# Shorter prologue, GpSimd share of the middle normalisation, split odd/even sums in the first sweep rows, folded output transpose, and spread final stores

A Trainium2 kernel in raw Bass, reviewed for correctness before it was run.

## The reference

~~~python
import numpy as np
import jax
import jax.numpy as jnp
def _softmax(x, axis=-1):
    return jax.nn.softmax(x, axis=axis)
def _gelu(x):
    return jax.nn.gelu(x, approximate=True)
def _silu(x):
    return jax.nn.silu(x)
def _sigmoid(x):
    return jax.nn.sigmoid(x)
def _layernorm(x, axis=-1, eps=1e-05):
    m = jnp.mean(x, axis=axis, keepdims=True)
    v = jnp.var(x, axis=axis, keepdims=True)
    return (x - m) / jnp.sqrt(v + eps)
def _scatter_add(tgt, idx, src, axis=0):
    return tgt.at[idx].add(src)
def _segment_sum(src, seg, n):
    return jax.ops.segment_sum(src, seg, n)
kernel_name = 'mk_adj_resnorm_d2_adj_r2_eb8da8'
def setup_inputs(seed: int=0):
    np.random.seed(seed)
    _w = jnp.asarray
    def _rec_inputs():
        import jax
        import jax.numpy as jnp
        _gk = jax.random.key(seed)
        x = 0.0001732 + 1 * jax.random.normal(jax.random.fold_in(_gk, 1), (5120, 64), jnp.float32)
        _a = jax.random.bernoulli(jax.random.fold_in(_gk, 2), 0.0015625, (5120, 5120))
        _af = _a.astype(jnp.float32)
        _af = _af * jax.random.uniform(jax.random.fold_in(_gk, 3), (5120, 5120), jnp.float32, 0.05, 0.02)
        adj = _af
        return (x, adj)
    x, adj = _rec_inputs()
    def _L0_gnn_setup():
        import jax, jax.numpy as jnp
        import numpy as np
        N_USERS = 2048
        N_ITEMS = 3072
        EMB = 64
        LN_EPS = 1e-05
        key = jax.random.key(seed)
        ks = jax.random.split(key, 10)
        N = N_USERS + N_ITEMS
        ego = jax.random.normal(ks[0], (N, EMB), jnp.float32)
        adj = (jax.random.uniform(ks[1], (N, N), jnp.float32) < 0.01).astype(jnp.float32) * 0.02
        xav = float(np.sqrt(6.0 / (EMB + EMB)))
        W_u = jax.random.uniform(ks[2], (EMB, EMB), jnp.float32, -xav, xav)
        W_i = jax.random.uniform(ks[3], (EMB, EMB), jnp.float32, -xav, xav)
        diag_u = jax.random.uniform(ks[4], (N_USERS,), jnp.float32, 0.99, 1.01)
        diag_i = jax.random.uniform(ks[5], (N_ITEMS,), jnp.float32, 0.99, 1.01)
        par_u = jax.random.uniform(ks[6], (2,), jnp.float32, 0.0, 0.99)
        par_i = jax.random.uniform(ks[7], (2,), jnp.float32, 0.0, 0.99)
        ln_gamma = jnp.ones((EMB,), jnp.float32)
        ln_beta = jnp.zeros((EMB,), jnp.float32)
        return {'ego_embeddings': ego, 'adj': adj, 'W_u': W_u, 'diag_u': diag_u, 'par_u': par_u, 'W_i': W_i, 'diag_i': diag_i, 'par_i': par_i, 'ln_gamma': ln_gamma, 'ln_beta': ln_beta}
    _L0_gnn_all = _L0_gnn_setup()
    _L0_gnn_in = {k: v for k, v in _L0_gnn_all.items() if k in ('W_u', 'diag_u', 'par_u', 'W_i', 'diag_i', 'par_i', 'ln_gamma', 'ln_beta')}
    del _L0_gnn_all
    def _L1_gnn_setup():
        import jax, jax.numpy as jnp
        import numpy as np
        N, IN_F, OUT_F, K = (8192, 64, 64, 4)
        key = jax.random.key(seed)
        k1, k2, k3 = jax.random.split(key, 3)
        x = jax.random.normal(k1, (N, IN_F), dtype=jnp.float32)
        L_scaled = jax.random.normal(k2, (N, N), dtype=jnp.float32) / np.sqrt(N)
        fan_in, fan_out = (K * IN_F, OUT_F)
        bound = np.sqrt(6.0 / (fan_in + fan_out))
        weight = jax.random.uniform(k3, (K, IN_F, OUT_F), dtype=jnp.float32, minval=-bound, maxval=bound)
        bias = jnp.zeros((OUT_F,), dtype=jnp.float32)
        return {'x': x, 'L_scaled': L_scaled, 'weight': weight, 'bias': bias}
    _L1_gnn_all = _L1_gnn_setup()
    _L1_gnn_in = {k: v for k, v in _L1_gnn_all.items() if k in ('weight', 'bias')}
    del _L1_gnn_all
    return {'x': x, 'adj': adj, 'L0_gnn_W_u': _L0_gnn_in['W_u'], 'L0_gnn_diag_u': _L0_gnn_in['diag_u'], 'L0_gnn_par_u': _L0_gnn_in['par_u'], 'L0_gnn_W_i': _L0_gnn_in['W_i'], 'L0_gnn_diag_i': _L0_gnn_in['diag_i'], 'L0_gnn_par_i': _L0_gnn_in['par_i'], 'L0_gnn_ln_gamma': _L0_gnn_in['ln_gamma'], 'L0_gnn_ln_beta': _L0_gnn_in['ln_beta'], 'L1_gnn_weight': _L1_gnn_in['weight'], 'L1_gnn_bias': _L1_gnn_in['bias']}
def reference(x, adj, L0_gnn_W_u, L0_gnn_diag_u, L0_gnn_par_u, L0_gnn_W_i, L0_gnn_diag_i, L0_gnn_par_i, L0_gnn_ln_gamma, L0_gnn_ln_beta, L1_gnn_weight, L1_gnn_bias):
    import jax
    import jax.numpy as jnp
    def _L0_gnn_ref(ego_embeddings, adj, W_u, diag_u, par_u, W_i, diag_i, par_i, ln_gamma, ln_beta):
        import jax, jax.numpy as jnp
        import numpy as np
        N_USERS = 2048
        N_ITEMS = 3072
        EMB = 64
        LN_EPS = 1e-05
        nu = diag_u.shape[0]
        res = ego_embeddings
        ego_u = ego_embeddings[:nu]
        ego_i = ego_embeddings[nu:]
        u = par_u[0] * par_u[1] * (diag_u[:, None] * ego_u @ W_u) + ego_u
        i = par_i[0] * par_i[1] * (diag_i[:, None] * ego_i @ W_i) + ego_i
        e = jnp.concatenate([u, i], axis=0)
        h = adj @ (adj.T @ e)
        mu = jnp.mean(h, axis=-1, keepdims=True)
        var = jnp.var(h, axis=-1, keepdims=True)
        out = (h - mu) * jax.lax.rsqrt(var + LN_EPS) * ln_gamma + ln_beta + res
        return out
    def _L1_gnn_ref(x, L_scaled, weight, bias):
        import jax, jax.numpy as jnp
        import numpy as np
        N, IN_F, OUT_F, K = (8192, 64, 64, 4)
        Tx_prev2 = x
        Tx_prev1 = L_scaled @ x
        out = Tx_prev2 @ weight[0]
        if K > 1:
            out = out + Tx_prev1 @ weight[1]
        for k in range(2, K):
            Tx_curr = 2.0 * (L_scaled @ Tx_prev1) - Tx_prev2
            out = out + Tx_curr @ weight[k]
            Tx_prev2, Tx_prev1 = (Tx_prev1, Tx_curr)
        return out + bias
    x = _layernorm(x + _L0_gnn_ref(x, adj, L0_gnn_W_u, L0_gnn_diag_u, L0_gnn_par_u, L0_gnn_W_i, L0_gnn_diag_i, L0_gnn_par_i, L0_gnn_ln_gamma, L0_gnn_ln_beta), axis=-1)
    x = _layernorm(x + _L1_gnn_ref(x, adj, L1_gnn_weight, L1_gnn_bias), axis=-1)
    return x
_drawn_inputs = setup_inputs
def setup_inputs(seed=0):
    import zlib
    import numpy as np
    out = dict(_drawn_inputs(seed))
    spreads = {'L0_gnn_ln_gamma': (1.0, 0.2), 'L0_gnn_ln_beta': (0.0, 0.1), 'L1_gnn_bias': (0.0, 0.1)}
    factors = {'L0_gnn_diag_u': 8.0, 'L0_gnn_W_i': 6.213, 'L0_gnn_diag_i': 8.0}
    for name, (base, spread) in spreads.items():
        noise = np.random.default_rng([zlib.crc32(name.encode()), seed]).standard_normal(out[name].shape)
        drawn = base * np.exp(spread * noise) if base else spread * noise
        out[name] = jnp.asarray(drawn.astype(out[name].dtype))
    for name, factor in factors.items():
        out[name] = (out[name] * factor).astype(out[name].dtype)
    return out
~~~

## The kernel before

This version passed the check below.

Parts that the change does not touch are left out, as marked.

~~~python
from contextlib import ExitStack
import concourse.bass as bass
from concourse import mybir
F32 = mybir.dt.float32
BF16 = mybir.dt.bfloat16
ALU = mybir.AluOpType
ACT = mybir.ActivationFunctionType
AX = mybir.AxisListType.X
P = 128
H = 64
PH = 2 * H
Q32 = 32
BANK = 512
PW = 256
PB = PW // P
NQ = P // Q32
EPS = 1e-5
RAW = 2
TURNED = 2
MORE_TURNED = 2
AT = 2
SPAN = 2
SLOTS = 4
BESIDE = 2
ACROSS = 3
DMA = 16
def resnorm_chebyshev(nc, x, adj, W_u, diag_u, par_u, W_i, diag_i, par_i, gamma, beta, weight, bias, out):
    N = adj.shape[0]
    NU = diag_u.shape[0]
    NB = N // P
    NG = N // BANK
    NJ = N // PW
    GB = BANK // P
    NS = NG // 2
    SB = 2 * GB
    UB = NU // P
    assert x.shape[1] == H and N % (2 * BANK) == 0 and NU % P == 0 and NG % 2 == 0 and NJ % 2 == 0
    assert (2 * NG) % TURNED == 0 and UB % 2 == 0
    with ExitStack() as ctx:
        def sb(name, shape, dt=F32):
            return ctx.enter_context(nc.sbuf_tensor(name, shape, dt))
        def sem(name):
            return ctx.enter_context(nc.semaphore(name))
# ... lines 44 to 100 left out
        rows = sb("rows", [P, 3, H])
        bias_column = sb("bias_column", [P, 1])
        banks = [ctx.enter_context(nc.psum_tensor(f"bank{i}", [P, BANK], F32)) for i in range(8)]
        h_bank = banks[0:NS]
        t_bank = banks[5]
        turn_bank = banks[6:8]
        sum_bank = banks[6:8]
        back_bank = banks[5]
        odd_bank = banks[4]
        pt_bank = banks[4]
        o_bank = banks[3]
        out_bank = banks[1:3]
        consts_loaded = sem("consts_loaded")
        x_loaded = sem("x_loaded")
        xq_loaded = sem("xq_loaded")
        xq_made = sem("xq_made")
        late_loaded = sem("late_loaded")
        zeroed = sem("zeroed")
        ident_made = sem("ident_made")
        diag_turned = sem("diag_turned")
        x_scaled = sem("x_scaled")
        x_turned = sem("x_turned")
        x_copied = sem("x_copied")
# ... lines 124 to 138 left out
        t_summed = sem("t_summed")
        t_copied = sem("t_copied")
        t_combined = sem("t_combined")
        t_ready = sem("t_ready")
        t_quartered = sem("t_quartered")
        h_copied = sem("h_copied")
        h_turned = sem("h_turned")
        y_copied = sem("y_copied")
        normed = sem("normed")
        dve_step = sem("dve_step")
        pool_step = sem("pool_step")
        var_made = sem("var_made")
        root_made = sem("root_made")
        w_cleared = sem("w_cleared")
        raw_loaded = [sem(f"raw_loaded{k}") for k in range(RAW)]
        pair_loaded = [sem(f"pair_loaded{k}") for k in range(SLOTS)]
        tile_turned = sem("tile_turned")
        tile_used = sem("tile_used")
        fold_cleared = sem("fold_cleared")
# ... lines 158 to 167 left out
        weights_made = sem("weights_made")
        xq_step = sem("xq_step")
        pt_turned = sem("pt_turned")
        pt_copied = sem("pt_copied")
        o_summed = sem("o_summed")
        o_copied = sem("o_copied")
        out_summed = sem("out_summed")
        out_taken = sem("out_taken")
        out_made = sem("out_made")
        out_stored = [sem(f"out_stored{k}") for k in range(2)]
        SEGS = [NS - 1 - k for k in range(NS)]
        DOWN = [NG - 1 - k for k in range(NG)]
        TILED = BESIDE
        ITEMS = TILED * PB
        T1 = TILED * NG
        assert TILED == RAW and TILED == NS - 3 and TILED * GB == 2 * ITEMS and ITEMS % AT == 0
        assert NG == 10 and SPAN == 2
        FINISH = 4
        PAIR = 2 * NG
        ROWS2_ORDER = DOWN[1:]
        ROWS3 = [0, 7, 9, 8, 1, 6, 2, 5, 4, 3]
        LOW_BANK = {0: 6, 7: 7, 9: 0, 8: 6, 1: 7, 6: 6, 2: 7, 5: 6, 4: 7, 3: 6}
        UP, DIAG, LOW = range(3)
        LAST_LOW = [(7, 3), None, (7, 2), (7, 1), (7, 0), (9, 0), (8, 3), (8, 2), (8, 1), (8, 0), (1, 0),
# ... lines 192 to 209 left out
        DIAGS = [g for kind, g, _ in late if kind == DIAG]
# ... lines 211 to 219 left out
        for j in range(NG):
            row_end[ROWS2 + j] = T2 + low_end[j] + 1
        def place1(g, c, n):
            return TURNED + g % 2 if g == c else n % TURNED
        def late_place(n):
# ... lines 225 to 243 left out
        assert all(load_of[n] < SLOTS or loads[load_of[n] - SLOTS][2] < n for n in range(len(all_tiles)))
        def free_after(u):
            return T1 + loads[u - SLOTS][2] if u >= SLOTS else (T1 - 1, None, None, None)[u]
        def load_part(queue, u, q):
            g, window, _ = loads[u]
            rows_of = adj.rearrange("(w b g i) n -> w g i b n", b=GB * NQ, g=SPAN, i=Q32)[g // SPAN][g % SPAN]
            at_column = (window * NQ + q) * SPAN * P
            queue.dma_start(pairs[u % SLOTS][Q32 * q:Q32 * (q + 1), :].rearrange("p (b n) -> p b n", b=GB * NQ),
                            rows_of[:, :, at_column:at_column + SPAN * P]).then_inc(pair_loaded[u % SLOTS], DMA)
        def by_chunk(a, width):
            return a.rearrange("p (k f) -> p k f", f=width)
        def wide(a, count):
            return a.rearrange("p (k o) -> p k o", o=1).to_broadcast([P, count, H])
        def quarter(a, g, q):
            return a.rearrange("(w q c g j) f -> w g q j c f", q=NQ, c=GB, g=SPAN, j=Q32)[g // SPAN][g % SPAN][q]
        def chunk_order(a):
            return a.rearrange("p (q c j) -> p c q j", q=NQ, j=Q32)
        def split(a):
            return a.rearrange("p (c q j) -> p c q j", q=NQ, j=Q32)
        block = ctx.enter_context(nc.Block())
        @block.sync
        def _(sp):
            sp.dma_start(diag_rows[0:UB, :], diag_u.rearrange("(b p) -> b p", p=P)).then_inc(consts_loaded, DMA)
            sp.dma_start(diag_rows[UB:NB, :], diag_i.rearrange("(b p) -> b p", p=P)).then_inc(consts_loaded, DMA)
            sp.dma_start(e[:, :, :], x.rearrange("(b p) f -> p b f", p=P)).then_inc(x_loaded, DMA)
            sp.wait_ge(w_cleared, 1)
            for k, a in enumerate((W_u, W_i)):
                for half in range(2):
                    rows_of = slice(H * half, H * (half + 1))
                    sp.dma_start(w_pair[rows_of, k, rows_of], a).then_inc(consts_loaded, DMA)
            for k, a in enumerate((par_u, par_i)):
                sp.dma_start(par[:, 2 * k:2 * k + 2], a.rearrange("(o n) -> o n", o=1).to_broadcast([P, 2]))\
                    .then_inc(consts_loaded, DMA)
            seg_rows = adj.rearrange("(s b p) c -> s p b c", p=P, b=SB)
            tile_rows = adj.rearrange("(g b i) c -> g i b c", b=BANK // Q32, i=Q32)
            def load_layer0_tile(k, last, column):
                if last is not None:
                    sp.wait_ge(tile_turned, last + 1 + RAW)
                for q in (0, 2, 1, 3):
                    sp.dma_start(raw[k][Q32 * q:Q32 * (q + 1), :].rearrange("p (b c) -> p b c", c=P),
                                 tile_rows[2 * SEGS[k] + 1][:, :, bass.ds(column + P * q, P)])\
                        .then_inc(raw_loaded[k], DMA)
            def load_panel(slot, uses, column, tiles=(), first=False):
                for k, s in enumerate(SEGS):
                    if k < TILED:
                        sp.wait_ge(seg_done, (uses * 2 + slot) * TILED + (k + 1))
                    elif not first:
                        sp.wait_ge({BESIDE: beside_made, ACROSS: across_made}.get(k, low_made), uses * 2 + (slot - 1))
                    sp.dma_start(panels[slot][:, s * SB:(s + 1) * SB, :], seg_rows[s][:, :, bass.ds(column, PW)])\
                        .then_inc(seg_loaded[slot][s], DMA)
# ... lines 294 to 302 left out
            for u in range(len(loads)):
                if u == 1:
                    sp.wait_ge(at_made, NJ * ITEMS)
                elif u == 2:
                    sp.wait_ge(at_made, NJ * ITEMS)
                    sp.wait_ge(across_made, NJ)
                    sp.wait_ge(beside_made, NJ)
                elif u == 3:
                    sp.wait_ge(beside_used, NJ + 1)
                else:
                    sp.wait_ge(tile_turned, free_after(u) + 1 + RAW)
                for q in (1, 0):
                    load_part(sp, u, q)
        @block.gpsimd
        def _(pool):
            nc.gpsimd.memset(ident[:, :], 0.0).then_inc(pool_step, 1)
            nc.gpsimd.memset(both[:, :], 0.0).then_inc(pool_step, 1)
            pool.wait_ge(pool_step, 2)
            nc.gpsimd.affine_select(out=ident[:, :], in_=ident[:, :], compare_op=ALU.not_equal, fill=1.0,
                                    base=0, pattern=[[-1, P]], channel_multiplier=1).then_inc(ident_made, 1)
            nc.gpsimd.affine_select(out=both[:, :], in_=both[:, :], compare_op=ALU.not_equal, fill=1.0,
                                    base=0, pattern=[[-1, H]], channel_multiplier=1).then_inc(pool_step, 1)
            pool.wait_ge(pool_step, 3)
            nc.gpsimd.affine_select(out=both[:, :], in_=both[:, :], compare_op=ALU.not_equal, fill=1.0,
                                    base=-H, pattern=[[-1, H]], channel_multiplier=1).then_inc(ident_made, 1)
            nc.gpsimd.memset(zeros[:, :], 0.0).then_inc(zeroed, 1)
            pool.sem_inc(beside_moved, 1)
            def move_beside(j):
                pool.wait_ge(beside_made, j)
                pool.wait_ge(beside_used, j)
                for q in range(NQ):
                    for c in range(NQ):
                        last = nc.gpsimd.tensor_copy(moved[Q32 * c:Q32 * (c + 1), :, :, Q32 * q:Q32 * (q + 1)],
                                                     beside[Q32 * q:Q32 * (q + 1), :, c, :, :])
                last.then_inc(beside_moved, 1)
                pool.wait_ge(beside_moved, j + 1)
            pool.wait_ge(zeroed, 1)
            pool.wait_ge(ident_made, 2)
            move_beside(1)
            pool.wait_ge(t_ready, 1)
            for k, a in enumerate((gamma, beta, bias)):
                pool.dma_start(rows[:, k, :], a.rearrange("(o f) -> o f", o=1).to_broadcast([P, H]))\
# ... lines 345 to 354 left out
            move_beside(NQ + 2)
            pool.wait_ge(late_loaded, DMA * 5)
            pool.wait_ge(xq_loaded, DMA * NG * NQ)
            for half in range(2):
                move_beside(NQ + 3 + half)
                part = xq[:, half * NB // 2:(half + 1) * NB // 2, :]
                nc.gpsimd.tensor_tensor(out=part, in0=part, in1=part, op=ALU.add).then_inc(pool_step, 1)
                pool.wait_ge(pool_step, 4 + half)
            for half in range(2):
                move_beside(NQ + 5 + half)
                part = xq[:, half * NB // 2:(half + 1) * NB // 2, :]
                nc.gpsimd.tensor_tensor(out=part, in0=part, in1=rows[:, 1:2, :].to_broadcast([P, NB // 2, H]),
                                        op=ALU.add).then_inc(xq_made, 1)
                pool.wait_ge(xq_made, half + 1)
            for j in range(NQ + 7, NJ + 1):
                move_beside(j)
            pool.wait_ge(tile_used, TURNED + T1)
            pool.wait_ge(spread_used, NJ + 1)
            nc.gpsimd.memset(terms[:, :, H:3 * H], 0.0).then_inc(zeroed, 1)
            for n, g in enumerate(ROWS3):
                pool.wait_ge(out_made, n + 1)
                for q in range(NQ):
                    pool.dma_start(quarter(out, g, q), by_chunk(scratch[Q32 * q:Q32 * (q + 1), 2 + n % 2, 0:GB * H], H))\
                        .then_inc(out_stored[n % 2], DMA)
            for k in range(2):
                pool.wait_ge(out_stored[k], DMA * NQ * (NG // 2))
        @block.vector
        def _(dve):
            steps = [0]
            def chain(instruction):
                steps[0] += 1
                instruction.then_inc(dve_step, 1)
                dve.wait_ge(dve_step, steps[0])
            roots = [0]
            def remove_mean(a, count):
# ... lines 390 to 393 left out
            def variance(squares_of, count):
                var = stats[:, 0, 0:count]
                chain(nc.vector.tensor_reduce(out=var, in_=squares_of, axis=AX, op=ALU.add))
                nc.vector.tensor_scalar(var, var, 1.0 / H, EPS, ALU.mult, ALU.add).then_inc(var_made, 1)
            def inverse_root(count):
                inv = stats[:, 2, 0:count]
                roots[0] += 1
                dve.wait_ge(root_made, roots[0])
                chain(nc.vector.reciprocal(inv, stats[:, 1, 0:count]))
                return wide(inv, count)
            dve.sem_inc(tile_turned, RAW)
            nc.vector.memset(w_pair[:, :, :], 0.0).then_inc(w_cleared, 1)
            dve.wait_ge(consts_loaded, DMA * 8)
            chain(nc.vector.tensor_tensor(scales[:, 0:1], par[:, 0:1], par[:, 1:2], ALU.mult))
            chain(nc.vector.tensor_tensor(scales[:, 1:2], par[:, 2:3], par[:, 3:4], ALU.mult))
            for k in range(2):
                chain(nc.vector.tensor_scalar(w_pair[:, k, :], w_pair[:, k, :], scales[:, k:k + 1], None, ALU.mult))
            dve.wait_ge(diag_turned, 1)
            chain(nc.vector.tensor_copy(diag[:, :], t_bank[:, 0:NB]))
            dve.wait_ge(x_loaded, DMA)
            for s in SEGS:
                b = slice(s * SB, (s + 1) * SB)
                nc.vector.tensor_tensor(xq[:, b, :], e[:, b, :], wide(diag[:, b], SB), ALU.mult).then_inc(x_scaled, 1)
            for n, s in enumerate(SEGS):
                b = slice(s * SB, (s + 1) * SB)
                dve.wait_ge(e_product, n + 1)
                nc.vector.tensor_tensor(e[:, b, :], by_chunk(banks[n % 2][:, :], H), e[:, b, :], ALU.add)\
                    .then_inc(e_made, 1)
            def turn_pair_tile(n, place, last):
                u = load_of[n]
                dve.wait_ge(pair_loaded[u % SLOTS], DMA * NQ * (u // SLOTS + 1))
                if last is not None:
                    dve.wait_ge(tile_used, last + 1 + TURNED)
                part_of = pairs[u % SLOTS].rearrange("p (b c g i) -> p g b c i", c=GB, g=SPAN, i=Q32)
                nc.vector.transpose(turned[place].rearrange("p (c b i) -> p b c i", c=GB, i=Q32),
                                    part_of[:, all_tiles[n][1] % SPAN]).then_inc(tile_turned, 1)
            def turn_tile(slot, loads, place, last):
                dve.wait_ge(raw_loaded[slot], loads)
                if last is not None:
                    dve.wait_ge(tile_used, last + 1 + TURNED)
                nc.vector.transpose(turned[place].rearrange("p (c b i) -> p b c i", c=GB, i=Q32),
                                    raw[slot].rearrange("p (b c i) -> p b c i", c=GB, i=Q32))\
# ... lines 436 to 447 left out
            def turn_across(slot, j):
                dve.wait_ge(spread_made, j)
                segment = panels[slot][:, SEGS[ACROSS] * SB:(SEGS[ACROSS] + 1) * SB, :]
                nc.vector.transpose(across.rearrange("p cc c b i -> p b (cc c) i"),
                                    segment.rearrange("p b (c i) -> p b c i", i=Q32)).then_inc(across_made, 1)
            def turn_beside(slot, j):
                dve.wait_ge(beside_moved, j)
                segment = panels[slot][:, SEGS[BESIDE] * SB:(SEGS[BESIDE] + 1) * SB, :]
                nc.vector.transpose(beside.rearrange("p cc c b i -> p b (cc c) i"),
                                    segment.rearrange("p b (c i) -> p b c i", i=Q32)).then_inc(beside_made, 1)
            def quarter_t(m):
                for q in range(NQ):
# ... lines 460 to 509 left out
            nc.vector.tensor_tensor(w_sums1[lo, :], w[lo, 1, :], w[lo, 3, :], ALU.subtract).then_inc(weights_made, 1)
            nc.vector.tensor_scalar(w_sums1[hi, :], w[hi, 2, :], 2.0, None, ALU.mult).then_inc(weights_made, 1)
            nc.vector.tensor_scalar(w_sums2[lo, :], w[lo, 2, :], 2.0, None, ALU.mult).then_inc(weights_made, 1)
            nc.vector.tensor_scalar(w_sums2[hi, :], w[hi, 3, :], 2.0, None, ALU.mult).then_inc(weights_made, 1)
            nc.vector.tensor_scalar(w_sums3[:, :], w[:, 3, :], 2.0, None, ALU.mult).then_inc(weights_made, 1)
            with dve.Fori(NG - 1 - NG // 2, NG - 1) as m:
                def center_two():
# ... lines 517 to 523 left out
            quarter_t(NG - 1)
            turn_beside(1, NJ)
            turn_low(1, NJ, range(NQ - 1))
            def norm_step(n, step):
                y, sq = by_chunk(norm_terms[n], H), by_chunk(squares[:, :], H)
                k = slice(2 * SEGS[n] * GB, 2 * (SEGS[n] + 1) * GB)
                if step == 0:
                    dve.wait_ge(y_copied, n + 1)
                    variance(by_chunk(norm_squares[n], H), 2 * GB)
                elif step == 1:
                    chain(nc.vector.tensor_tensor(y, y, inverse_root(2 * GB), ALU.mult))
                elif step == 2:
                    chain(nc.vector.tensor_tensor(y, y, xq[:, k, :], ALU.add))
                    chain(nc.vector.tensor_tensor(sq, y, y, ALU.mult))
                elif step == 3:
                    variance(sq, 2 * GB)
                else:
                    if n == 1:
                        dve.wait_ge(tile_used, TURNED + T1)
                        dve.wait_ge(spread_used, NJ + 1)
                    nc.vector.tensor_tensor(terms[:, k, 0:H], y, inverse_root(2 * GB), ALU.mult).then_inc(normed, 1)
            def sweep1_tile(n, g, c):
                if g == c and g >= 2:
                    dve.wait_ge(diag_used, g - 1)
                turn_pair_tile(n, place1(g, c, n), T1 + n - TURNED)
# ... lines 549 to 558 left out
            for n in range(2, PAIR):
                sweep1_tile(n, *first_rows[n])
                norm_steps(min(len(steps_left), 2 if n == 2 else 1))
            nc.vector.memset(squares[0:H, :], 0.0).then_inc(fold_cleared, 1)
            def write_q(g):
                dve.wait_ge(row_back, g + 1)
# ... lines 565 to 589 left out
            def late_tile(n):
                place, last = late_place(n)
                if last is None and place >= TURNED:
                    dve.wait_ge(diag_used, NG - TURNED + 1 + place - TURNED)
                turn_pair_tile(NG * NG + n, place, last)
            def finish(n):
                y, sq = by_chunk(scratch[:, 2 + n % 2, 0:GB * H], H), by_chunk(squares[:, 0:GB * H], H)
                if n >= 2:
                    dve.wait_ge(out_stored[n % 2], DMA * NQ * (n // 2))
                dve.wait_ge(out_summed, n + 1)
                halves = by_chunk(out_bank[n % 2][:, :], PH)
                chain(nc.vector.tensor_copy(y, halves[:, :, 0:H]))
                nc.vector.tensor_tensor(y, halves[:, :, H:PH], y, ALU.add).then_inc(out_taken, 1)
                dve.wait_ge(out_taken, n + 1)
                chain(nc.vector.tensor_tensor(sq, y, y, ALU.mult))
                variance(sq, GB)
                nc.vector.tensor_tensor(y, y, inverse_root(GB), ALU.mult).then_inc(out_made, 1)
            for n in range(len(late)):
                late_tile(n)
                if n == TURNED - 1:
                    write_q(NG - 1)
                if n == TURNED:
                    write_u(NG - 1)
                for i, g in enumerate(ROWS2_ORDER):
                    if write_at[i] == n:
                        write_r(ROWS1 + i, g)
                if n - 1 - FINISH in low_end:
                    finish(low_end.index(n - 1 - FINISH))
            for j in range(NG):
                if low_end[j] + 1 + FINISH >= len(late):
                    finish(j)
        @block.scalar
        def _(act):
            for n in range(NS):
                act.wait_ge(x_turned, n + 1)
                if n >= 2:
                    act.wait_ge(e_product, n - 1)
                nc.scalar.copy(scratch[:, n % 2, :], turn_bank[n % 2][:, :]).then_inc(x_copied, 1)
            act.sem_inc(at_copied, 2)
            act.sem_inc(spread_made, 1)
            def copy_turned(i, before):
                act.wait_ge(at_made, before + (i + 1))
                act.wait_ge(at_used, before + (i + 1))
                nc.scalar.copy(at_turned[i % AT], turn_bank[i % 2][:, :]).then_inc(at_copied, 1)
            def spread_across(j, first, end):
                if first == 0:
                    act.wait_ge(across_made, j)
# ... lines 637 to 643 left out
            def keep_t(slot, j):
                act.wait_ge(t_summed, j + 1)
                nc.scalar.copy(t_sum[:, :], t_bank[:, 0:PW]).then_inc(t_copied, 1)
                act.wait_ge(t_combined, j + 1)
                nc.scalar.copy(t_cols[:, slot, :], t_bank[:, PW:PW + PB * H]).then_inc(t_ready, 1)
            def layer0_panel(slot, j):
                for i in range(ITEMS):
# ... lines 651 to 662 left out
            def take_h(n, s):
                if n < TILED:
                    act.wait_ge(at_used, AT + (NJ - 1) * ITEMS + (n + 1) * PB)
                    act.wait_ge(tile_used, TURNED + T1 - TILED + n + 1)
                elif n == BESIDE:
                    act.wait_ge(beside_used, NJ + 1)
# ... lines 669 to 736 left out
            def take_up(i, g):
                n, part = ROWS1 + i, slice(0, H) if g in DIAGS else slice(0, P)
                load_through(row_end[n] - T1)
                act.wait_ge(tile_used, TURNED + row_end[n])
                nc.scalar.copy(split(scratch[part, i % 2, :]), chunk_order(sum_bank[i % 2][part, :]))\
                    .then_inc(row_copied, 1)
                act.wait_ge(row_copied, n + 1)
                nc.scalar.copy(sums2[part, g * BANK:(g + 1) * BANK], scratch[part, i % 2, :]).then_inc(row_kept, 1)
            def take_late_diag(n, g):
                load_through(NG * NG + n + 1)
                act.wait_ge(tile_used, TURNED + T2 + n + 1)
                nc.scalar.copy(split(sums2[H:P, g * BANK:(g + 1) * BANK]),
                               chunk_order(sum_bank[ROWS2_ORDER.index(g) % 2][H:P, :])).then_inc(late_diag_kept, 1)
            def take_low(j):
                n = ROWS2 + j
                load_through(row_end[n] - T1)
                act.wait_ge(tile_used, TURNED + row_end[n])
                nc.scalar.copy(split(scratch[:, n % 2, :]), chunk_order(banks[LOW_BANK[ROWS3[j]]][:, :]))\
                    .then_inc(row_copied, 1)
            def take_q(g, parity):
                load_through(row_end[g] - T1)
                act.wait_ge(tile_used, TURNED + row_end[g])
                nc.scalar.copy(split(scratch[0:H, parity, :]), chunk_order(sum_bank[parity][0:H, :]))\
                    .then_inc(row_copied, 1)
                act.wait_ge(row_copied, g + 1)
                nc.scalar.copy(sums1[0:H, g * BANK:(g + 1) * BANK], scratch[0:H, parity, :]).then_inc(row_kept, 1)
            def take_u(g, parity):
                act.wait_ge(diag_used, g + 1)
                nc.scalar.copy(split(scratch[H:P, parity, :]), chunk_order(sum_bank[parity][H:P, :]))\
                    .then_inc(u_copied, 1)
                act.wait_ge(u_copied, g + 1)
                nc.scalar.copy(sums1[H:P, g * BANK:(g + 1) * BANK], scratch[H:P, parity, :]).then_inc(row_kept, 1)
            take_q(0, 0)
            take_u(0, 0)
            take_q(1, 1)
            for row in range(2, NG):
                load_through(row * NG + 2)
                take_u(row - 1, 1 - row % 2)
                load_through(row * NG + NG - row)
                act.wait_ge(tile_used, row * (NG - 1) + (TURNED + T1 + NG))
                nc.scalar.copy(squares[H:P, :], odd_bank[H:P, :]).then_inc(odd_copied, 1)
                take_q(row, row % 2)
            take_u(NG - 1, 1)
            def take_p(i):
                act.wait_ge(pt_turned, i + 1)
                nc.scalar.copy(p_turned, pt_bank[0:H, :]).then_inc(pt_copied, 1)
            def take_output(i):
                act.wait_ge(o_summed, 2 * (i + 1))
                nc.scalar.activation(o_turned, o_bank[:, :], ACT.Identity, bias=bias_column[:, :]).then_inc(o_copied, 1)
            for n, (kind, g, c) in enumerate(late):
                if n - 1 in low_end:
# ... lines 788 to 795 left out
                    take_late_diag(n, g)
                if n in low_end:
                    take_low(low_end.index(n))
                if n - 3 in low_end:
                    j = low_end.index(n - 3)
                    load_through(NG * NG + low_end[j] + 1 + FINISH)
                    root(2 * NS + j, GB)
            take_output(NG - 1)
            root(2 * NS + NG - 1, GB)
        @block.tensor
        def _(pe):
            pe.sem_inc(seg_done, 2 * TILED)
            pe.sem_inc(low_used, 1)
            pe.sem_inc(spread_used, 1)
            pe.sem_inc(beside_used, 1)
            pe.sem_inc(at_used, AT)
            pe.sem_inc(tile_used, TURNED)
            pe.wait_ge(ident_made, 2)
            pe.wait_ge(consts_loaded, DMA * 8)
            nc.tensor.transpose(t_bank[:, 0:NB], diag_rows[:, :], ident[0:NB, 0:NB]).then_inc(diag_turned, 1)
            def turn_x(n, s):
                pe.wait_ge(x_scaled, n + 1)
                if n >= 2:
                    pe.wait_ge(x_copied, n - 1)
                for c in range(SB // 2):
                    b = s * SB + 2 * c
                    last = nc.tensor.transpose(turn_bank[n % 2][:, c * P:(c + 1) * P],
                                               xq[:, b:b + 2, :].rearrange("p k f -> p (k f)"), ident[:, :])
# ... lines 824 to 834 left out
            for n, s in enumerate(SEGS):
                if n + 1 < NS:
                    turn_x(n + 1, SEGS[n + 1])
                multiply_x(n, s)
            def add_t(slot, k, half, half_count, signal=None):
                s = SEGS[k]
                last = None
# ... lines 842 to 850 left out
            UNITS = [(k, cc) for k in range(NS) for cc in range(PB)]
# ... lines 852 to 992 left out
            def add_tile_halves(t, place, c, bank, first, last_tile, middle=None, odd_first=False):
                pe.wait_ge(tile_turned, t + 1 + RAW)
                for i in range(GB):
# ... lines 996 to 998 left out
                    last = nc.tensor.matmul(bank[H * odd:H * (odd + 1), :], terms[:, c * GB + i, 2 * H:3 * H],
                                            turned[place][:, i * BANK:(i + 1) * BANK],
                                            start=(first and i < 2 or odd_first and i == 1),
                                            stop=(last_tile and i >= GB - 2), skip_group_check=True)
                last.then_inc(tile_used, 1)
            def add_diag_and_low(t, places, g, parity, c, bank, first, middle=None):
                pe.wait_ge(tile_turned, t + 2 + RAW)
                for i in range(GB):
# ... lines 1007 to 1011 left out
                    if i == GB - 1:
                        diag_tile.then_inc(tile_used, 1)
                    low_tile = nc.tensor.matmul(bank[0:H, :], terms[:, c * GB + i, 2 * H:3 * H],
                                                turned[places[1]][:, i * BANK:(i + 1) * BANK],
                                                start=(first and i == 0), stop=False, skip_group_check=True)
                    if i == GB - 1:
                        low_tile.then_inc(tile_used, 1)
            def turn_row(n, parity, width):
                pe.wait_ge(row_copied, n + 1)
                for c in range(GB):
# ... lines 1022 to 1024 left out
            def add_diag(g, i):
                last = nc.tensor.matmul(sum_bank[g % 2][H:P, :], terms[:, g * GB + i, H:2 * H],
                                        turned[place1(g, g, 0)][:, i * BANK:(i + 1) * BANK], start=False,
                                        stop=(i == GB - 1), skip_group_check=True)
                if i == GB - 1:
                    last.then_inc(diag_used, 1)
            def turn_u(g):
                pe.wait_ge(u_copied, g + 1)
                for c in range(GB):
                    last = nc.tensor.transpose(back_bank[:, c * P:(c + 1) * P], scratch[:, g % 2, c * P:(c + 1) * P],
                                               ident[:, :])
                last.then_inc(u_back, 1)
            def add_tile_p(t, place, c, parity, first, middle=None, diag=None):
                pe.wait_ge(tile_turned, t + 1 + RAW)
                for i in range(GB):
                    if i == GB // 2 and middle:
                        middle()
                    apart = i % 2 and diag is None
                    last = nc.tensor.matmul(odd_bank[H:P, :] if apart else sum_bank[parity][0:H, :],
                                            terms[:, c * GB + i, 0:H],
                                            turned[place][:, i * BANK:(i + 1) * BANK], start=(first and i == 1),
                                            stop=False, skip_group_check=True)
                    if diag is not None:
                        add_diag(diag, i)
                last.then_inc(tile_used, 1)
            def fold(row, parity):
                pe.wait_ge(odd_copied, row - 1)
                pe.wait_ge(fold_cleared, 1)
                nc.tensor.matmul(sum_bank[parity][0:H, :], both[:, :], squares[:, :], start=False, stop=False,
                                 skip_group_check=True)
            def sweep1_row(row, parity, tile):
                pe.wait_ge(u_copied, row - 1)
                nc.tensor.matmul(sum_bank[parity][:, :], zeros[:, 0:P], zeros[:, :], start=True, stop=False,
                                 skip_group_check=True)
                for k, c in enumerate(DOWN):
# ... lines 1060 to 1075 left out
                    if c == row - 2 and k == 4:
                        middle = lambda: (turn_u(row - 1), fold(row, parity))
                    elif c == row - 2:
                        middle = lambda: fold(row, parity)
                    add_tile(tile + k, place, c, parity, False, k == NG - 1, slice(0, PH), middle)
            def turn_q(g):
                if g >= 1:
                    pe.wait_ge(u_written, g)
                turn_row(g, g % 2, PH)
            pe.wait_ge(zeroed, 2)
            for n, (g, c) in enumerate(first_rows):
                if n % 4 == 0:
                    pe.wait_ge(normed, n // 4 + 1)
                if n == PAIR - 1:
                    pe.wait_ge(row_written, 1)
                    for i in range(GB):
                        add_diag(0, i)
                middle = {0: lambda: turn_h(NS - 1, SEGS[-1]), PAIR - 2: lambda: turn_q(0),
                          PAIR - 1: lambda: turn_u(0)}.get(n)
                add_tile(T1 + n, place1(g, c, n), c, g, n in (0, 2), n in (PAIR - 3, PAIR - 1), slice(0, PH), middle)
            for g in range(2, NG):
                sweep1_row(g, g % 2, T1 + g * NG)
            turn_q(NG - 1)
            pe.wait_ge(row_written, NG)
            for i in range(GB):
                add_diag(NG - 1, i)
            turn_u(NG - 1)
            def turn_p(i, g):
                if i == 0:
# ... lines 1105 to 1121 left out
            def output_p(i, g):
                pe.wait_ge(pt_copied, i + 1)
                nc.tensor.matmul(o_bank[H:PH, :], w_p[:, :], p_turned, start=(g == NG - 1), stop=True)\
                    .then_inc(o_summed, 1)
            def turn_output(i):
                pe.wait_ge(o_copied, i + 1)
                if i >= 2:
                    pe.wait_ge(out_taken, i - 1)
                for c in range(GB):
                    last = nc.tensor.transpose(out_bank[i % 2][:, c * P:(c + 1) * P], o_turned[:, c * P:(c + 1) * P],
                                               ident[:, :])
                last.then_inc(out_summed, 1)
            def between(n):
                if n - 1 in up_end:
                    i = up_end.index(n - 1)
                    turn_row(ROWS1 + i, i % 2, H)
                if n - 1 in low_end:
                    turn_p(low_end.index(n - 1), ROWS3[low_end.index(n - 1)])
                if n == len(late) - 2:
                    turn_p(NG - 1, ROWS3[-1])
# ... lines 1142 to 1180 left out
_INS = ["x", "adj", "L0_gnn_W_u", "L0_gnn_diag_u", "L0_gnn_par_u", "L0_gnn_W_i", "L0_gnn_diag_i", "L0_gnn_par_i",
        "L0_gnn_ln_gamma", "L0_gnn_ln_beta", "L1_gnn_weight", "L1_gnn_bias"]
def kernel(**inputs):
# ... lines 1184 to 1188 left out
    for name in _INS:
        a = _np.ascontiguousarray(inputs[name])
        arrays[f"in_{name}"] = a
        args.append(nc.dram_tensor(f"in_{name}", a.shape, mybir.dt.from_np(a.dtype), kind="ExternalInput").ap())
    shape = inputs["x"].shape
    args.append(nc.dram_tensor("out_0", shape, F32, kind="ExternalOutput").ap())
# ... lines 1195 to 1198 left out
~~~

## The change

The change shortens the critical path at several points. `x` arrives in five segment loads with their own semaphores, the small weights move to the Activation queue, and GpSimd takes the residual add and the square of normalisation segments 1 to 4. Rows 0 and 1 of the first sweep send odd chunks to spare PSUM banks 4 and 3, so that two 64-column matmuls can run side by side, and a `both` matmul folds the odd sums back. At the end one `both` matmul replaces a transpose plus an add, and the last two row groups are stored from SP and Activation.

~~~diff
--- before.py
+++ after.py
@@ -106,13 +106,15 @@
         turn_bank = banks[6:8]
         sum_bank = banks[6:8]
         back_bank = banks[5]
         odd_bank = banks[4]
+        first_odd_bank = (banks[4], banks[3])
         pt_bank = banks[4]
         o_bank = banks[3]
         out_bank = banks[1:3]
         consts_loaded = sem("consts_loaded")
-        x_loaded = sem("x_loaded")
+        diag_loaded = sem("diag_loaded")
+        x_loaded = [sem(f"x_loaded{k}") for k in range(NS)]
         xq_loaded = sem("xq_loaded")
         xq_made = sem("xq_made")
         late_loaded = sem("late_loaded")
         zeroed = sem("zeroed")
@@ -144,8 +146,11 @@
         h_copied = sem("h_copied")
         h_turned = sem("h_turned")
         y_copied = sem("y_copied")
         normed = sem("normed")
+        norm_scaled = sem("norm_scaled")
+        norm_squared = sem("norm_squared")
+        first_odd_copied = sem("first_odd_copied")
         dve_step = sem("dve_step")
         pool_step = sem("pool_step")
         var_made = sem("var_made")
         root_made = sem("root_made")
@@ -173,8 +178,9 @@
         o_copied = sem("o_copied")
         out_summed = sem("out_summed")
         out_taken = sem("out_taken")
         out_made = sem("out_made")
+        last_stored = sem("last_stored")
         out_stored = [sem(f"out_stored{k}") for k in range(2)]
         SEGS = [NS - 1 - k for k in range(NS)]
         DOWN = [NG - 1 - k for k in range(NG)]
         TILED = BESIDE
@@ -249,8 +255,11 @@
             rows_of = adj.rearrange("(w b g i) n -> w g i b n", b=GB * NQ, g=SPAN, i=Q32)[g // SPAN][g % SPAN]
             at_column = (window * NQ + q) * SPAN * P
             queue.dma_start(pairs[u % SLOTS][Q32 * q:Q32 * (q + 1), :].rearrange("p (b n) -> p b n", b=GB * NQ),
                             rows_of[:, :, at_column:at_column + SPAN * P]).then_inc(pair_loaded[u % SLOTS], DMA)
+        def store(queue, n, q, stored):
+            queue.dma_start(quarter(out, ROWS3[n], q),
+                            by_chunk(scratch[Q32 * q:Q32 * (q + 1), 2 + n % 2, 0:GB * H], H)).then_inc(stored, DMA)
         def by_chunk(a, width):
             return a.rearrange("p (k f) -> p k f", f=width)
         def wide(a, count):
             return a.rearrange("p (k o) -> p k o", o=1).to_broadcast([P, count, H])
@@ -262,19 +271,14 @@
             return a.rearrange("p (c q j) -> p c q j", q=NQ, j=Q32)
         block = ctx.enter_context(nc.Block())
         @block.sync
         def _(sp):
-            sp.dma_start(diag_rows[0:UB, :], diag_u.rearrange("(b p) -> b p", p=P)).then_inc(consts_loaded, DMA)
-            sp.dma_start(diag_rows[UB:NB, :], diag_i.rearrange("(b p) -> b p", p=P)).then_inc(consts_loaded, DMA)
-            sp.dma_start(e[:, :, :], x.rearrange("(b p) f -> p b f", p=P)).then_inc(x_loaded, DMA)
-            sp.wait_ge(w_cleared, 1)
-            for k, a in enumerate((W_u, W_i)):
-                for half in range(2):
-                    rows_of = slice(H * half, H * (half + 1))
-                    sp.dma_start(w_pair[rows_of, k, rows_of], a).then_inc(consts_loaded, DMA)
-            for k, a in enumerate((par_u, par_i)):
-                sp.dma_start(par[:, 2 * k:2 * k + 2], a.rearrange("(o n) -> o n", o=1).to_broadcast([P, 2]))\
-                    .then_inc(consts_loaded, DMA)
+            sp.dma_start(diag_rows[0:UB, :], diag_u.rearrange("(b p) -> b p", p=P)).then_inc(diag_loaded, DMA)
+            sp.dma_start(diag_rows[UB:NB, :], diag_i.rearrange("(b p) -> b p", p=P)).then_inc(diag_loaded, DMA)
+            x_rows = x.rearrange("(b p) f -> p b f", p=P)
+            for k, s in enumerate(SEGS):
+                b = slice(s * SB, (s + 1) * SB)
+                sp.dma_start(e[:, b, :], x_rows[:, b, :]).then_inc(x_loaded[k], DMA)
             seg_rows = adj.rearrange("(s b p) c -> s p b c", p=P, b=SB)
             tile_rows = adj.rearrange("(g b i) c -> g i b c", b=BANK // Q32, i=Q32)
             def load_layer0_tile(k, last, column):
                 if last is not None:
@@ -312,8 +316,13 @@
                 else:
                     sp.wait_ge(tile_turned, free_after(u) + 1 + RAW)
                 for q in (1, 0):
                     load_part(sp, u, q)
+            for n in (NG - 2, NG - 1):
+                sp.wait_ge(out_made, n + 1)
+                for q in range(NQ if n == NG - 2 else NQ // 2):
+                    store(sp, n, q, last_stored)
+            sp.wait_ge(last_stored, DMA * NQ * 2)
         @block.gpsimd
         def _(pool):
             nc.gpsimd.memset(ident[:, :], 0.0).then_inc(pool_step, 1)
             nc.gpsimd.memset(both[:, :], 0.0).then_inc(pool_step, 1)
@@ -370,15 +379,22 @@
                 move_beside(j)
             pool.wait_ge(tile_used, TURNED + T1)
             pool.wait_ge(spread_used, NJ + 1)
             nc.gpsimd.memset(terms[:, :, H:3 * H], 0.0).then_inc(zeroed, 1)
-            for n, g in enumerate(ROWS3):
+            nc.gpsimd.memset(scratch[0:H, 2:4, :], 0.0).then_inc(zeroed, 1)
+            for n in range(1, NS):
+                y, sq = by_chunk(norm_terms[n], H), by_chunk(squares[:, :], H)
+                k = slice(2 * SEGS[n] * GB, 2 * (SEGS[n] + 1) * GB)
+                pool.wait_ge(norm_scaled, n)
+                nc.gpsimd.tensor_tensor(out=y, in0=y, in1=xq[:, k, :], op=ALU.add).then_inc(pool_step, 1)
+                pool.wait_ge(pool_step, 5 + n)
+                nc.gpsimd.tensor_tensor(out=sq, in0=y, in1=y, op=ALU.mult).then_inc(norm_squared, 1)
+            for n in range(NG - 2):
                 pool.wait_ge(out_made, n + 1)
                 for q in range(NQ):
-                    pool.dma_start(quarter(out, g, q), by_chunk(scratch[Q32 * q:Q32 * (q + 1), 2 + n % 2, 0:GB * H], H))\
-                        .then_inc(out_stored[n % 2], DMA)
+                    store(pool, n, q, out_stored[n % 2])
             for k in range(2):
-                pool.wait_ge(out_stored[k], DMA * NQ * (NG // 2))
+                pool.wait_ge(out_stored[k], DMA * NQ * (NG // 2 - 1))
         @block.vector
         def _(dve):
             steps = [0]
             def chain(instruction):
@@ -402,18 +418,18 @@
                 chain(nc.vector.reciprocal(inv, stats[:, 1, 0:count]))
                 return wide(inv, count)
             dve.sem_inc(tile_turned, RAW)
             nc.vector.memset(w_pair[:, :, :], 0.0).then_inc(w_cleared, 1)
-            dve.wait_ge(consts_loaded, DMA * 8)
+            dve.wait_ge(diag_turned, 1)
+            chain(nc.vector.tensor_copy(diag[:, :], t_bank[:, 0:NB]))
+            dve.wait_ge(consts_loaded, DMA * 6)
             chain(nc.vector.tensor_tensor(scales[:, 0:1], par[:, 0:1], par[:, 1:2], ALU.mult))
             chain(nc.vector.tensor_tensor(scales[:, 1:2], par[:, 2:3], par[:, 3:4], ALU.mult))
             for k in range(2):
                 chain(nc.vector.tensor_scalar(w_pair[:, k, :], w_pair[:, k, :], scales[:, k:k + 1], None, ALU.mult))
-            dve.wait_ge(diag_turned, 1)
-            chain(nc.vector.tensor_copy(diag[:, :], t_bank[:, 0:NB]))
-            dve.wait_ge(x_loaded, DMA)
-            for s in SEGS:
+            for k, s in enumerate(SEGS):
                 b = slice(s * SB, (s + 1) * SB)
+                dve.wait_ge(x_loaded[k], DMA)
                 nc.vector.tensor_tensor(xq[:, b, :], e[:, b, :], wide(diag[:, b], SB), ALU.mult).then_inc(x_scaled, 1)
             for n, s in enumerate(SEGS):
                 b = slice(s * SB, (s + 1) * SB)
                 dve.wait_ge(e_product, n + 1)
@@ -529,14 +545,20 @@
                 k = slice(2 * SEGS[n] * GB, 2 * (SEGS[n] + 1) * GB)
                 if step == 0:
                     dve.wait_ge(y_copied, n + 1)
                     variance(by_chunk(norm_squares[n], H), 2 * GB)
+                elif step == 1 and n == 0:
+                    chain(nc.vector.tensor_tensor(y, y, inverse_root(2 * GB), ALU.mult))
                 elif step == 1:
-                    chain(nc.vector.tensor_tensor(y, y, inverse_root(2 * GB), ALU.mult))
-                elif step == 2:
+                    nc.vector.tensor_tensor(y, y, inverse_root(2 * GB), ALU.mult).then_inc(norm_scaled, 1)
+                elif step == 2 and n == 0:
                     chain(nc.vector.tensor_tensor(y, y, xq[:, k, :], ALU.add))
                     chain(nc.vector.tensor_tensor(sq, y, y, ALU.mult))
+                elif step == 2:
+                    pass
                 elif step == 3:
+                    if n >= 1:
+                        dve.wait_ge(norm_squared, n)
                     variance(sq, 2 * GB)
                 else:
                     if n == 1:
                         dve.wait_ge(tile_used, TURNED + T1)
@@ -596,11 +618,9 @@
                 y, sq = by_chunk(scratch[:, 2 + n % 2, 0:GB * H], H), by_chunk(squares[:, 0:GB * H], H)
                 if n >= 2:
                     dve.wait_ge(out_stored[n % 2], DMA * NQ * (n // 2))
                 dve.wait_ge(out_summed, n + 1)
-                halves = by_chunk(out_bank[n % 2][:, :], PH)
-                chain(nc.vector.tensor_copy(y, halves[:, :, 0:H]))
-                nc.vector.tensor_tensor(y, halves[:, :, H:PH], y, ALU.add).then_inc(out_taken, 1)
+                nc.vector.tensor_copy(y, by_chunk(out_bank[n % 2][:, 0:GB * H], H)).then_inc(out_taken, 1)
                 dve.wait_ge(out_taken, n + 1)
                 chain(nc.vector.tensor_tensor(sq, y, y, ALU.mult))
                 variance(sq, GB)
                 nc.vector.tensor_tensor(y, y, inverse_root(GB), ALU.mult).then_inc(out_made, 1)
@@ -619,8 +639,16 @@
                 if low_end[j] + 1 + FINISH >= len(late):
                     finish(j)
         @block.scalar
         def _(act):
+            act.wait_ge(w_cleared, 1)
+            for k, a in enumerate((W_u, W_i)):
+                for half in range(2):
+                    rows_of = slice(H * half, H * (half + 1))
+                    act.dma_start(w_pair[rows_of, k, rows_of], a).then_inc(consts_loaded, DMA)
+            for k, a in enumerate((par_u, par_i)):
+                act.dma_start(par[:, 2 * k:2 * k + 2], a.rearrange("(o n) -> o n", o=1).to_broadcast([P, 2]))\
+                    .then_inc(consts_loaded, DMA)
             for n in range(NS):
                 act.wait_ge(x_turned, n + 1)
                 if n >= 2:
                     act.wait_ge(e_product, n - 1)
@@ -765,8 +793,13 @@
                 nc.scalar.copy(split(scratch[H:P, parity, :]), chunk_order(sum_bank[parity][H:P, :]))\
                     .then_inc(u_copied, 1)
                 act.wait_ge(u_copied, g + 1)
                 nc.scalar.copy(sums1[H:P, g * BANK:(g + 1) * BANK], scratch[H:P, parity, :]).then_inc(row_kept, 1)
+            for g in range(2):
+                n = PAIR - 6 + 2 * g
+                load_through(n)
+                act.wait_ge(tile_used, TURNED + T1 + n)
+                nc.scalar.copy(scratch[H:P, 2 + g, :], first_odd_bank[g][H:P, :]).then_inc(first_odd_copied, 1)
             take_q(0, 0)
             take_u(0, 0)
             take_q(1, 1)
             for row in range(2, NG):
@@ -801,8 +834,11 @@
                     load_through(NG * NG + low_end[j] + 1 + FINISH)
                     root(2 * NS + j, GB)
             take_output(NG - 1)
             root(2 * NS + NG - 1, GB)
+            act.wait_ge(out_made, NG)
+            for q in range(NQ // 2, NQ):
+                store(act, NG - 1, q, last_stored)
         @block.tensor
         def _(pe):
             pe.sem_inc(seg_done, 2 * TILED)
             pe.sem_inc(low_used, 1)
@@ -810,9 +846,9 @@
             pe.sem_inc(beside_used, 1)
             pe.sem_inc(at_used, AT)
             pe.sem_inc(tile_used, TURNED)
             pe.wait_ge(ident_made, 2)
-            pe.wait_ge(consts_loaded, DMA * 8)
+            pe.wait_ge(diag_loaded, DMA * 2)
             nc.tensor.transpose(t_bank[:, 0:NB], diag_rows[:, :], ident[0:NB, 0:NB]).then_inc(diag_turned, 1)
             def turn_x(n, s):
                 pe.wait_ge(x_scaled, n + 1)
                 if n >= 2:
@@ -1033,15 +1069,15 @@
                 for c in range(GB):
                     last = nc.tensor.transpose(back_bank[:, c * P:(c + 1) * P], scratch[:, g % 2, c * P:(c + 1) * P],
                                                ident[:, :])
                 last.then_inc(u_back, 1)
-            def add_tile_p(t, place, c, parity, first, middle=None, diag=None):
+            def add_tile_p(t, place, c, parity, first, middle=None, diag=None, odd_sums=odd_bank, together=False):
                 pe.wait_ge(tile_turned, t + 1 + RAW)
                 for i in range(GB):
                     if i == GB // 2 and middle:
                         middle()
-                    apart = i % 2 and diag is None
-                    last = nc.tensor.matmul(odd_bank[H:P, :] if apart else sum_bank[parity][0:H, :],
+                    apart = i % 2 and diag is None and not together
+                    last = nc.tensor.matmul(odd_sums[H:P, :] if apart else sum_bank[parity][0:H, :],
                                             terms[:, c * GB + i, 0:H],
                                             turned[place][:, i * BANK:(i + 1) * BANK], start=(first and i == 1),
                                             stop=False, skip_group_check=True)
                     if diag is not None:
@@ -1081,19 +1117,31 @@
             def turn_q(g):
                 if g >= 1:
                     pe.wait_ge(u_written, g)
                 turn_row(g, g % 2, PH)
+            def first_fold(g):
+                pe.wait_ge(first_odd_copied, g + 1)
+                pe.wait_ge(zeroed, 3)
+                nc.tensor.matmul(sum_bank[g][0:H, :], both[:, :], scratch[:, 2 + g, :], start=False, stop=False,
+                                 skip_group_check=True)
             pe.wait_ge(zeroed, 2)
+            for g in range(2):
+                nc.tensor.matmul(sum_bank[g][:, :], zeros[:, 0:P], zeros[:, :], start=True, stop=False,
+                                 skip_group_check=True)
             for n, (g, c) in enumerate(first_rows):
                 if n % 4 == 0:
                     pe.wait_ge(normed, n // 4 + 1)
                 if n == PAIR - 1:
                     pe.wait_ge(row_written, 1)
                     for i in range(GB):
                         add_diag(0, i)
-                middle = {0: lambda: turn_h(NS - 1, SEGS[-1]), PAIR - 2: lambda: turn_q(0),
-                          PAIR - 1: lambda: turn_u(0)}.get(n)
-                add_tile(T1 + n, place1(g, c, n), c, g, n in (0, 2), n in (PAIR - 3, PAIR - 1), slice(0, PH), middle)
+                middle = {0: lambda: turn_h(NS - 1, SEGS[-1]), PAIR - 3: lambda: first_fold(0),
+                          PAIR - 2: lambda: (first_fold(1), turn_q(0)), PAIR - 1: lambda: turn_u(0)}.get(n)
+                if n == PAIR - 1:
+                    add_tile(T1 + n, place1(g, c, n), c, g, False, True, slice(0, PH), middle)
+                else:
+                    add_tile_p(T1 + n, place1(g, c, n), c, g, n in (0, 2), middle, None, first_odd_bank[g],
+                               n >= PAIR - 4)
             for g in range(2, NG):
                 sweep1_row(g, g % 2, T1 + g * NG)
             turn_q(NG - 1)
             pe.wait_ge(row_written, NG)
@@ -1127,10 +1175,10 @@
                 pe.wait_ge(o_copied, i + 1)
                 if i >= 2:
                     pe.wait_ge(out_taken, i - 1)
                 for c in range(GB):
-                    last = nc.tensor.transpose(out_bank[i % 2][:, c * P:(c + 1) * P], o_turned[:, c * P:(c + 1) * P],
-                                               ident[:, :])
+                    last = nc.tensor.matmul(out_bank[i % 2][:, c * H:(c + 1) * H], o_turned[:, c * P:(c + 1) * P],
+                                            both[:, :], start=True, stop=True)
                 last.then_inc(out_summed, 1)
             def between(n):
                 if n - 1 in up_end:
                     i = up_end.index(n - 1)
~~~

## The check

The check is the build for the chip, then a run in the instruction-level simulator with its race detector on. The run must end, and the outputs must be finite and agree with the reference within bounds. The ways it can end:

A. it passes
B. a data race: two accesses to the same memory (SBUF, PSUM or DRAM) that nothing orders, a PSUM bank conflict among them
C. a semaphore race: a wait that different increments can meet, or an increment or clear that is not ordered with a wait and can change what the wait sees
D. deadlock or hang: instructions wait on each other for ever, whether the build finds the cycle, the simulator stops, or the run times out
E. NaN or inf turns up in an output or on the way
F. wrong values: finite, but they differ from the reference by more than the check allows
G. a read of memory that was never written or still holds another tile's data, or an access out of bounds
H. the build refuses the kernel: no space, an operand or instruction that the hardware rules do not allow, or a check of the builder such as low-precision accumulation
I. the chip stops the program with an error

## The review, before the run

Sizes: NG=10, NS=5, NQ=4, PAIR=20, T1=20, TURNED=2.

**Banks 4 and 3 as `first_odd_bank` (least trusted).** They are h_bank[4] and h_bank[3], the first two segments taken.
- Row 0 first writes bank 4 at n=0, i=1, after `pe.wait_ge(normed, 1)`. That implies segment 0 was copied.
- Row 1 first writes bank 3 at n=2, behind the tile_turned wait. DVE must finish all 20 norm steps of segments 1–4 before tile 18, and the loop gives 17 by then. At least three steps, including the `y_copied` wait for segment 1, therefore precede tile 2.
- The bank into which `turn_h` writes is not shown. Old code already wrote bank 6 around `turn_h(NS-1)` and bank 7 soon after, so it is not those. Writing back into h_bank[s] would be safe; rotating over bank 4 would race.

**Odd sums, counted.** The parameters of `first`, `last` and `normed` fit blocks (0,a),(0,b),(1,a),(1,b).
- `together` starts at n=16. Row 0's last split tile is 13 and row 1's is 15. ACT waits for `TURNED + T1 + n` with n=14 and 16, exactly tiles 0–13 and 0–15.
- `start=(first and i == 1)` opens each odd bank once. Even chunks land on banks 6 and 7, which the new `zeros` matmuls have set.
- Partitions H:P need the zero start: `add_diag(0, i)` and the full-width tile 19 accumulate there. Before tile 19 the H:2H columns were zero, so dropping them loses nothing.
- `first_fold(0)` lies inside tile 17, before the tile_used that releases `take_q(0)`. `first_fold(1)` lies inside tile 18. Row 2 rewrites bank 4 only after fold 0 has waited for ACT's read.
- These groups are read without a stop, but `odd_bank` already was. Bank 3 is left unstopped before it serves as `o_bank`.

**scratch[:, 2:4].** Pool zeros 0:H, ACT fills H:P, and `first_fold` waits for both (`first_odd_copied`, `zeroed` 3). `finish` reuses the slots much later, through `out_summed`. Visible earlier code uses only slots 0 and 1. A hidden use around `take_h` that Pool's waits do not cover would race with the memset.

**GpSimd norm.** pool_step is 5 after the xq halves, so `5 + n` is exact for n=1..4.
- `y` goes DVE → `norm_scaled` → Pool → pool_step wait → `norm_squared` → DVE.
- `squares` is a single buffer. Pool's write for n+1 needs `norm_scaled` n+1, which follows DVE's chained reduce for n. The steps are taken as sequential.
- The later memset of `squares` follows `norm_squared` 4.
- Pool waits for layer 0 (`TURNED + T1`, `NJ + 1`), which DVE's step 4 for n=1 already waited for. No cycle appears.

**ACT order.** The new waits need only tiles up to 15. Root 9 already required load 7, because DVE turns tile 14 before that step. No deadlock was found.

**Prologue.** consts_loaded has 4+2 DMAs against a wait for 6. diag_loaded has 2 against 2. Each x semaphore has one. PE no longer waits for the weights itself, but `w_pair` is chained on DVE before the first `x_scaled`.

**Output.** The matmul gives `o_turned[j] + o_turned[j+H]` for 64 columns, with four disjoint ranges in one bank. Each start clears bits, not data, as the Trainium skill's "PSUM — Partial Sum Buffer" says. DVE reads exactly 0:256. `out_taken` still guards bank reuse.

**Stores.** Pool stores n=0..7, four per parity, 256 per semaphore, matching both its final wait and finish(8)/finish(9). `last_stored` gets 4+2 from SP and 2 from ACT, 8×16=128, equal to the wait.

**Numerics.** Only the fp32 summation order changes.

A 0.69, B 0.13, C 0.02, D 0.04, E 0.01, F 0.05, G 0.02, H 0.03, I 0.01

Forecast: A.

## The result

The version passed the check. It also gave the right result on a Trainium2 chip.

## Which parts matter

Each of these was run through the same check:

- the change without its part at lines 533 to 769 (from `elif step == 1:`) of the kernel before: deadlocked ("DeadlockException: Deadlock detected! / simulate(): machine quiescent with 43 timeline(s) still parked — deadlock: /   core 0 I-1049: parked on SemWait { wait: SyncWait { sync_type: semaphore, id: 100, ant_name: Some("consts_loaded"), wait_mode: sem_ge_imm, wait_value: Some(96), wait_reg: None }, receive_overhead_ns: 7 }")

## Why

The version passed, and it was also right on a chip. One run with a part left out exists, and it bears on the prologue; the rest below is read from the code.

**Constants.** Six loads raise `consts_loaded`: four of `W_u` and `W_i`, two of `par_u` and `par_i`. Each adds 16, so the total is 96, which meets `dve.wait_ge(consts_loaded, DMA * 6)`.
- In code order, DVE issues `nc.vector.memset(w_pair[:, :, :], 0.0).then_inc(w_cleared, 1)`. It then waits for `diag_turned`, copies `diag`, and waits for 96.
- ACT starts with `act.wait_ge(w_cleared, 1)` and then issues the six loads. DVE's increment stands before DVE's wait, so there is no cycle.
- Of the loads, PE's transpose now waits for `pe.wait_ge(diag_loaded, DMA * 2)` alone; its wait for `ident_made` stays.
- The run without lines 533 to 769 lost the ACT loads, while SP had already given them up. No shown instruction then raised `consts_loaded`, and the message names that semaphore with `wait_value: Some(96)`. DVE's wait is the only one shown with that value.
- Had PE kept `DMA * 8`, 96 would never have reached 128 (not run).

**Odd sums.** Rows 0 and 1 put odd chunks into banks 4 and 3 until `n >= PAIR - 4`, that is n = 16.
- ACT copies after `act.wait_ge(tile_used, TURNED + T1 + n)` with n = 14 and 16, so the split tiles of row 0, then those of row 1, are done, if the unprinted `first_rows` takes the two rows in turn, two tiles at a time.
- `first_fold` waits for `first_odd_copied` and for `pe.wait_ge(zeroed, 3)`. The third increment is Pool's zeroing of `scratch[0:H, 2:4, :]`.
- A wait for 2 would not by itself order that memset (not run).
- The two `zeros` matmuls with `start=True` prepare all partitions of banks 6 and 7, so later matmuls with `start=False` accumulate on zero, `add_diag` into `H:P` included.

**GpSimd normalisation.** `pool_step` stands at 5 after the two `xq` halves. The wait for `5 + n` therefore orders each add before its square, for n = 1 to 4. For these n, `norm_step` reads `squares` only after `dve.wait_ge(norm_squared, n)`. Its chained reduce comes before the next `norm_scaled`, so the single buffer is not overwritten early. Dropping the `pool_step` wait would leave no semaphore between the add and the square (not run).

**Output.** `both` holds two stacked identities, so the matmul adds `o_turned` rows j and j + 64 while it turns the chunk. Four groups of 64 columns fill 0:256, exactly what DVE copies. Each group is one matmul, so a later `start=True` in the bank clears bits and loses no sum.

**Stores.** Pool stores eight row groups: 4 × 64 = 256 on each `out_stored`. That matches its final wait and those of `finish(8)` and `finish(9)`. Leaving the old final wait, `NG // 2`, would have asked for 320 and hung (not run). `last_stored` receives 4 + 2 + 2 stores of 16, which is 128.

**Not settled.** The left-out run stops on the constants, so it says nothing of the odd sums, the normalisation or the output. The bank that `turn_h` writes, the list `first_rows` and the order inside `norm_steps` are not printed; only the pass of the whole version speaks for them.

## On a chip

A simulator pass alone leaves chip timing open: the Trainium skill's "PSUM — Partial Sum Buffer" says colliding engines in one bank and quadrant raise an error and are not arbitrated, and this version gives banks 3 and 4 a new writer and reader. The one reported chip result was right; the waits on `tile_used` and `first_odd_copied` quoted above order ACT's copies between the split tiles and the folds at other timings too, and no speed is shown.

## The review in hindsight

The forecast was right. The count "consts_loaded has 4+2 DMAs against a wait for 6" is the one item a run bears on directly: with the ACT loads removed, the wait for 96 parks. The review counted but did not write out the handshake from DVE's `w_cleared` to ACT's loads and back to DVE, which is what excludes a cycle there.

One step was weaker than stated: "Old code already wrote bank 6 around `turn_h(NS-1)` and bank 7 soon after, so it is not those." In the old order row 1 opened bank 7 only at n = 2, after the `turn_h` call at n = 0. The new `zeros` matmul writes bank 7 before n = 0. Had `turn_h` used bank 7, the old code could still have been right and the new zeros lost. The printed lines exclude this only for bank 6; for bank 7 the pass of the whole version has to stand in.

The review's argument for bank 3, its `pool_step` count and its store counts agree with the code as far as it is printed.

## What to carry to other kernels

When loads move from one queue to another, recount the increments on each semaphore and check that every wait still has its producers; here the loss of six loads parked a wait for 96. Check in code order the producer's own wait against the consumer's earlier signal, since the two can form a cycle. When a matmul that opens a PSUM bank moves earlier, check every other writer and reader of that bank between the old and the new place, since the matmul overwrites its output and its start clears the written bits of the whole bank in the quadrants it covers.
